# A change to a kernel

A Trainium2 kernel in Tile for eight cores. Each change is traced through the code before it is run; then its result is given, and at the end why.

## The inputs

From the reference program:

~~~python
kernel_name = 'mk_cond_seq_d1_seqx_r4_8a4a62'
~~~

The reference program's inputs, by name, type and shape, before any split over the cores:

~~~text
x: bfloat16 [16, 256, 256]
cond_1024: bfloat16 [16, 256]
L0_cond_adaln_mamba_w: bfloat16 [256, 768]
L0_cond_adaln_mamba_b: bfloat16 [768]
L0_cond_adaln_mlp_w: bfloat16 [256, 768]
L0_cond_adaln_mlp_b: bfloat16 [768]
L0_cond_mlp_w1: bfloat16 [256, 512]
L0_cond_mlp_w2: bfloat16 [256, 512]
L0_cond_mlp_w3: bfloat16 [512, 256]
L0_cond_fwd_in_w: bfloat16 [256, 1024]
L0_cond_fwd_xproj_w: bfloat16 [512, 640]
L0_cond_fwd_dt_bias: bfloat16 [512]
L0_cond_fwd_A_log: bfloat16 [512, 64]
L0_cond_fwd_D: bfloat16 [512]
L0_cond_fwd_out_w: bfloat16 [512, 256]
L0_cond_bwd_in_w: bfloat16 [256, 1024]
L0_cond_bwd_xproj_w: bfloat16 [512, 640]
L0_cond_bwd_dt_bias: bfloat16 [512]
L0_cond_bwd_A_log: bfloat16 [512, 64]
L0_cond_bwd_D: bfloat16 [512]
L0_cond_bwd_out_w: bfloat16 [512, 256]
~~~

## The kernel

This version passes the check below. Lines that stand in the diff are not repeated here, as marked.

~~~python
# ... lines 1 to 4 stand in the diff
ACTF = mybir.ActivationFunctionType
ENG = mybir.EngineType
EPS = 1e-5
PRE = "L0_cond_"
DIRS = ("fwd", "bwd")
# ... lines 10 to 16 stand in the diff
def kernel(tc, ins, outs):
# ... lines 18 to 27 stand in the diff
        ones = cp.tile([1, 128], BF, name="ones")
        nc.gpsimd.memset(IJ[:], 0.0)
        def diag(ap, n, base, step):
            nc.gpsimd.affine_select(out=ap, in_=ap, pattern=[[step, n]], compare_op=ALU.not_equal, fill=1.0, base=base, channel_multiplier=1)
        diag(IJ[:, 0, :], 128, 0, -1)
        diag(IJ[:, 1, 0:64], 64, -63, 1)
        diag(IJ[:, 1, 64:128], 64, -127, 1)
        diag(IJ[:, 2, 64:128], 64, 0, -1)
        diag(IJ[:, 2, 0:64], 64, -64, -1)
        nc.gpsimd.memset(M32[:], 0.0)
        for l in range(4):
            diag(M32[:], 32, -32 * l, -1)
        nc.gpsimd.memset(M64[:], 0.0)
# ... lines 41 to 51 stand in the diff
            dtX[d] = cp.tile([128, 8, L], BF, name=f"dtX_{d}")
            Ut[d] = cp.tile([128, 4, 512], BF, name=f"Ut_{d}")
# ... lines 54 to 65 stand in the diff
            rs = pool.tile([128, 4], F32, name=f"rs_{name}")
            xn = pool.tile([128, 4, 256], BF, name=f"xn_{name}")
            for k in range(4):
# ... lines 69 to 322 stand in the diff
        ):
            def tmisc():
                return ps2.tile([128, 512], F32, name="tmisc")
            w1 = tp.tile([128, 2, 512], BF, name="w1")
            w2 = tp.tile([128, 2, 512], BF, name="w2")
            w3 = tp.tile([128, 4, 256], BF, name="w3")
            nc.sync.dma_start(out=w1[:], in_=W["mlp_w1"].rearrange("(k p) n -> p k n", p=128))
            nc.sync.dma_start(out=w2[:], in_=W["mlp_w2"].rearrange("(k p) n -> p k n", p=128))
            nc.sync.dma_start(out=w3[:], in_=W["mlp_w3"].rearrange("(k p) n -> p k n", p=128))
            for f, d in enumerate(DIRS):
                yg[d] = tp.tile([128, 4, T], BF, name=f"yg_{d}")
                for tb in range(4):
                    ps = tmisc()
                    for dg in range(4):
                        o = ps[:, dg * 128:(dg + 1) * 128]
                        nc.tensor.matmul(o, lhsT=ysb[d][:, tb, dg * 128:(dg + 1) * 128], rhs=IJ[:, (2, 0)[f], :], start=True, stop=False)
                        nc.tensor.matmul(o, lhsT=dD[d][:, dg, :], rhs=xs[d][:, dg, tb * 128:(tb + 1) * 128], start=False, stop=True)
                    s = slice(tb * 128, (tb + 1) * 128)
                    nc.vector.tensor_tensor(out=yg[d][:, :, s], in0=ps[:].rearrange("p (g t) -> p g t", g=4), in1=sz[d][:, :, s], op=ALU.mult)
            ob = tp.tile([128, 4, 256], BF, name="ob")
            for k in range(4):
                ps = tmisc()
                for dg in range(4):
                    nc.tensor.matmul(ps[:, :256], lhsT=yg["bwd"][:, dg, k * 128:(k + 1) * 128], rhs=ow["bwd"][:, dg, :], start=(dg == 0), stop=(dg == 3))
                nc.vector.tensor_copy(out=ob[:, k, :], in_=ps[:, :256])
            x1 = tp.tile([128, 4, 256], F32, name="x1")
            for k in range(4):
                ps = tmisc()
                nc.tensor.matmul(ps[:, :256], lhsT=IJ[:, 1, :], rhs=ob[:, 3 - k, :], start=True, stop=False)
                for dg in range(4):
                    nc.tensor.matmul(ps[:, :256], lhsT=yg["fwd"][:, dg, k * 128:(k + 1) * 128], rhs=ow["fwd"][:, dg, :], start=False, stop=(dg == 3))
                nc.vector.tensor_tensor(out=x1[:, k, :], in0=ps[:, :256], in1=g1[:], op=ALU.mult)
                nc.vector.tensor_tensor(out=x1[:, k, :], in0=x1[:, k, :], in1=xt[:, k, :], op=ALU.add)
            xn2 = layernorm(tp, x1, "ln2")
            h2T = tp.tile([128, 2, 4, 128], BF, name="h2T")
            for dm in range(2):
                ps = tmisc()
                for tb in range(4):
                    nc.tensor.matmul(ps[:, tb * 128:(tb + 1) * 128], lhsT=xn2[:, tb, dm * 128:(dm + 1) * 128], rhs=IJ[:, 0, :], start=True, stop=True)
                for bp in range(2):
                    s = slice(bp * 64, bp * 64 + 64)
                    nc.vector.tensor_scalar(out=h2T[:, dm, :, s], in0=ps[:].rearrange("p (k t) -> p k t", k=4)[:, :, s], scalar1=m2[:, 2 + dm, bp:bp + 1], scalar2=m2[:, dm, bp:bp + 1], op0=ALU.mult, op1=ALU.add)
            gT = tp.tile([128, 4, T], BF, name="gT")
            for m in range(4):
                p1 = tmisc()
                for k in range(2):
                    nc.tensor.matmul(p1[:], lhsT=w1[:, k, m * 128:(m + 1) * 128], rhs=h2T[:, k].rearrange("p a b -> p (a b)"), start=(k == 0), stop=(k == 1))
                sg1 = tp.tile([128, T], BF, name="sg1", bufs=2)
                nc.scalar.activation(out=sg1[:], in_=p1[:], func=ACTF.Silu)
                p2 = tmisc()
                for k in range(2):
                    nc.tensor.matmul(p2[:], lhsT=w2[:, k, m * 128:(m + 1) * 128], rhs=h2T[:, k].rearrange("p a b -> p (a b)"), start=(k == 0), stop=(k == 1))
                nc.vector.tensor_tensor(out=gT[:, m, :], in0=p2[:], in1=sg1[:], op=ALU.mult)
            fin = tp.tile([128, 4, 256], BF, name="fin")
            for k in range(4):
                ps = tmisc()
                for m in range(4):
                    nc.tensor.matmul(ps[:, :256], lhsT=gT[:, m, k * 128:(k + 1) * 128], rhs=w3[:, m, :], start=(m == 0), stop=(m == 3))
                ft = tp.tile([128, 256], F32, name="ft", bufs=2)
                nc.vector.tensor_tensor(out=ft[:], in0=ps[:, :256], in1=g2[:], op=ALU.mult)
                nc.vector.tensor_tensor(out=fin[:, k, :], in0=ft[:], in1=x1[:, k, :], op=ALU.add)
            every = tp.tile([128, 8, 1024], BF, name="every")
            with tc.collective(replica_groups=[list(range(8))], shared_outs=[every[:]], sems=1) as cc:
                (recv,) = cc.sems
                cc.remote_dma_broadcast_einops(every[:], fin[:].rearrange("p k d -> p (k d)"), remote_sem=recv, repeat="R p f -> S p R f")
                cc.wait_inc(recv, 16, acquire=[every[:]])
            for r in range(8):
                for bp in range(2):
                    eng = (nc.sync, nc.scalar)[(r + bp) % 2]
                    eng.dma_start(out=out[2 * r + 1 - bp].rearrange("(k p) d -> p k d", p=64), in_=every[bp * 64:bp * 64 + 64, r, :].rearrange("p (k d) -> p k d", k=4))
~~~

## The check

Each version is built for the chip and then run in the instruction-level simulator with its race detector on. The run must end, and the outputs must be finite and agree with the reference within bounds. A version can fail by a data race, a semaphore race, a deadlock, NaN or inf, wrong values, a read of memory that it has not written, or a refusal by the build. The simulator fills memory that was never written with NaN and refuses most reads of bytes that still belong to an earlier tile. Tile gives a tile its slot at its first write; tiles of one tag take their slots in the order in which the code first writes them, while other ready work may be reordered; a deadlock over slots is found when the kernel is built. The race detector takes semaphore waits and drains, with what follows from them, as order. Queue order serves between TensorE's matmuls and transposes, except in the row-tile case below; on another engine it does not order a compute instruction's write after an earlier compute instruction's read, whatever the distance. It also counts as data races, when nothing orders them, two engines on one PSUM bank and 32-partition quadrant, reads included; two matmuls from different row tiles of one tiling mode into one bank and quadrant; and two Pool instructions in which different Q7 cores both read or both write the same 16 partitions, the cores being counted from each operand's start partition. A wait on an engine's compute instruction covers its earlier compute instructions. Most reads of SBUF or PSUM bytes last written under another tensor's name are refused, padding included.

## Change 1, to the kernel above

~~~diff
--- before.py
+++ after.py
@@ -1,4 +1,4 @@
-from concourse import bass, mybir
+from concourse import mybir
 BF = mybir.dt.bfloat16
 F32 = mybir.dt.float32
 ALU = mybir.AluOpType
@@ -10,7 +10,6 @@
 T = 512
 L = 256
 TC = 8
-NCH = L // TC
 def input_shard_spec():
     ax = ("core_a", "core_b", "hbm")
     return {"x": (ax, None, None), "cond_1024": (ax, None)}
@@ -18,10 +17,7 @@
     nc = tc.nc
     W = {k[len(PRE):]: v[:] for k, v in ins.items() if k.startswith(PRE)}
     x, cond, out = ins["x"][:], ins["cond_1024"][:], outs[0][:]
-    with (
-        tc.sbuf_pool(name="const", bufs=1) as cp,
-        tc.tile_pool(name="dram", bufs=1, space=bass.MemoryType.DRAM) as dp,
-    ):
+    with tc.sbuf_pool(name="const", bufs=1) as cp:
         IJ = cp.tile([128, 3, 128], BF, name="IJ")
         M32 = cp.tile([128, 32], BF, name="M32")
         M64 = cp.tile([128, 64], BF, name="M64")
@@ -41,11 +37,11 @@
         for l in range(2):
             diag(M64[:], 64, -64 * l, -1)
         nc.gpsimd.memset(ones[:], 1.0)
+        mhalf = cp.tile([128, 4], F32, name="mhalf")
+        nc.gpsimd.memset(mhalf[:], -0.5)
         xt = cp.tile([128, 4, 256], BF, name="xt")
-        for bp in range(2):
-            nc.sync.dma_start(out=xt[bp * 64:bp * 64 + 64], in_=x[1 - bp].rearrange("(k p) d -> p k d", p=64))
         ow, dD = {}, {}
-        xs, sz, dtX, Ut, Ax, dcb, yg, ysb, CT = {}, {}, {}, {}, {}, {}, {}, {}, {}
+        xs, sz, dtX, Ut, Ax, dcb, yg, ysb, CT, bc = {}, {}, {}, {}, {}, {}, {}, {}, {}, {}
         for d in DIRS:
             xs[d] = cp.tile([128, 4, T], BF, name=f"xs_{d}")
             sz[d] = cp.tile([128, 4, T], BF, name=f"sz_{d}")
@@ -54,12 +50,13 @@
             Ax[d] = cp.tile([128, 2, 8, 64], BF, name=f"Ax_{d}")
             dcb[d] = cp.tile([128, 4, 64], BF, name=f"dcb_{d}")
             CT[d] = cp.tile([128, L], BF, name=f"CT_{d}")
+            bc[d] = cp.tile([128, 4, 128], BF, name=f"bc_{d}")
             ysb[d] = cp.tile([128, 4, 512], BF, name=f"ysb_{d}")
-            nc.gpsimd.memset(Ax[d][:], 0.0)
+            dD[d] = cp.tile([128, 4, 128], BF, name=f"dD_{d}")
+            ow[d] = cp.tile([128, 4, 256], BF, name=f"ow_{d}")
         g1 = cp.tile([128, 256], F32, name="g1")
         g2 = cp.tile([128, 256], F32, name="g2")
         m2 = cp.tile([128, 4, 2], F32, name="m2")
-        bxd = dp.tile([2, 4, 2, 128, 32 * 64], BF, name="bxd")
         def layernorm(pool, src, name):
             st = pool.tile([128, 4, 6], F32, name=f"st_{name}")
             mv = pool.tile([128, 4, 2], F32, name=f"mv_{name}")
@@ -69,254 +66,344 @@
                 nc.vector.bn_stats(out=st[:, k, :], in_=src[:, k, :])
                 nc.vector.bn_aggr(out=mv[:, k, :], in_=st[:, k, :])
             nc.vector.tensor_scalar(out=rs[:], in0=mv[:, :, 1], scalar1=EPS, scalar2=None, op0=ALU.add)
-            nc.scalar.activation(out=rs[:], in_=rs[:], func=ACTF.Ln)
-            nc.scalar.activation(out=rs[:], in_=rs[:], func=ACTF.Exp, scale=-0.5)
+            nc.gpsimd.tensor_tensor(out=rs[:], in0=rs[:], in1=mhalf[:], op=ALU.pow)
             for k in range(4):
                 nc.vector.tensor_scalar(out=xn[:, k, :], in0=src[:, k, :], scalar1=mv[:, k, 0:1], scalar2=rs[:, k:k + 1], op0=ALU.subtract, op1=ALU.mult)
             return xn
+        CH = [2, 2, 4] + [TC] * (L // TC - 1)
+        CT0 = [sum(CH[:c]) for c in range(len(CH))]
+        CHUNK = [c for c, n in enumerate(CH) for _ in range(n)]
+        ORDER = [(c, f, g0, r) for c, n in enumerate(CH) for f in range(2) for g0 in range(0, 8, 16 // n) for r in range(2)]
+        Bx, E, A, Y, H, TMP, Cx = {}, {}, {}, {}, {}, {}, {}
         with (
-            tc.sbuf_pool(name="pre", bufs=1) as pp,
-            tc.psum_pool(name="psP", bufs=6) as ps0,
+            tc.sbuf_pool(name="early", bufs=1) as ep,
+            tc.psum_pool(name="psA", bufs=2) as psA,
+            tc.manual_schedule(engines={ENG.PE, ENG.DVE, ENG.Activation, ENG.Pool}),
         ):
-            def misc():
-                return ps0.tile([128, 512], F32, name="misc")
-            zero = pp.tile([128, 2048], BF, name="zero")
-            nc.vector.memset(zero[:], 0.0)
-            for di in range(2):
-                nc.gpsimd.dma_start(out=bxd[di].rearrange("a h p f -> p (a h) f"), in_=zero[:].unsqueeze(1).to_broadcast([128, 8, 2048]))
-            cT = pp.tile([128, 2, 2], BF, name="cT")
-            for k in range(2):
-                for bp in range(2):
-                    nc.scalar.dma_start(out=cT[:, k, bp:bp + 1], in_=cond[1 - bp, k * 128:(k + 1) * 128].unsqueeze(1))
-            adw, adb, inw, xpw, alog, dtb, Dk = {}, {}, {}, {}, {}, {}, {}
-            for s in ("mamba", "mlp"):
-                adw[s] = pp.tile([128, 2, 768], BF, name=f"adw_{s}")
-                nc.scalar.dma_start(out=adw[s][:], in_=W[f"adaln_{s}_w"].rearrange("(k p) n -> p k n", p=128))
-                adb[s] = pp.tile([1, 768], BF, name=f"adb_{s}")
-                nc.scalar.dma_start(out=adb[s][:], in_=W[f"adaln_{s}_b"].unsqueeze(0))
-            for d in DIRS:
-                inw[d] = pp.tile([128, 2, 1024], BF, name=f"inw_{d}")
-                nc.sync.dma_start(out=inw[d][:], in_=W[f"{d}_in_w"].rearrange("(k p) n -> p k n", p=128))
-                xpw[d] = pp.tile([128, 4, 640], BF, name=f"xpw_{d}")
-                nc.sync.dma_start(out=xpw[d][:], in_=W[f"{d}_xproj_w"].rearrange("(k p) n -> p k n", p=128))
-                alog[d] = pp.tile([128, 8, 64], BF, name=f"alog_{d}")
-                for r in range(2):
+            emitted = 0
+            def make_B(d, tb, h, lo, hi, eng):
+                if lo == 0:
+                    Bx[d, tb, h] = ep.tile([128, 32, 64], BF, name=f"Bx_{d}", bufs=2)
+                n = hi - lo
+                eng.tensor_tensor(out=Bx[d, tb, h][:, lo:hi], in0=bc[d][:, tb, 0:64].unsqueeze(1).to_broadcast([128, n, 64]), in1=M64[:, 32 * h + lo:32 * h + hi].unsqueeze(2).to_broadcast([128, n, 64]), op=ALU.mult)
+            def put_C(d, tb, h):
+                view = Cx[d, h][:].rearrange("p (t s) -> p t s", s=65)[:, :, 32 * h]
+                t0 = tb * 64 + h * 32
+                nc.gpsimd.tensor_copy(out=view, in_=CT[d][:, t0:t0 + 32])
+            def make_E(d, c, eng):
+                e = E[d, c] = ep.tile([128, 8, TC, 32], BF, name=f"E_{d}", bufs=2)
+                n, t0 = CH[c], CT0[c]
+                eng.tensor_tensor(out=e[:, :, 0:n], in0=dtX[d][:, :, t0:t0 + n].unsqueeze(3).to_broadcast([128, 8, n, 32]), in1=M32[:].unsqueeze(1).unsqueeze(1).to_broadcast([128, 8, n, 32]), op=ALU.mult)
+            def bank():
+                nonlocal emitted
+                if emitted >= len(ORDER):
+                    return
+                c, f, g0, r = ORDER[emitted]
+                emitted += 1
+                d, n = DIRS[f], CH[c]
+                G = 16 // n
+                if g0 == 0 and r == 0:
+                    A[d, c] = ep.tile([128, TC, 512], BF, name=f"A_{d}", bufs=3)
+                ag = psA.tile([128, 512], F32, name="arg")
+                R = slice(r * 64, r * 64 + 64)
+                for g in range(G):
                     for b in range(2):
-                        nc.scalar.dma_start(out=alog[d][(2 * r + b) * 32:(2 * r + b + 1) * 32], in_=W[f"{d}_A_log"].rearrange("(g r p) s -> r p g s", r=2, p=32)[r])
-                dtb[d] = pp.tile([128, 4], BF, name=f"dtb_{d}")
-                nc.scalar.dma_start(out=dtb[d][:], in_=W[f"{d}_dt_bias"].rearrange("(k p) -> p k", p=128))
-                Dk[d] = pp.tile([128, 4], BF, name=f"Dk_{d}")
-                nc.scalar.dma_start(out=Dk[d][:], in_=W[f"{d}_D"].rearrange("(k p) -> p k", p=128))
-                dD[d] = cp.tile([128, 4, 128], BF, name=f"dD_{d}")
-                ow[d] = cp.tile([128, 4, 256], BF, name=f"ow_{d}")
-                nc.sync.dma_start(out=ow[d][:], in_=W[f"{d}_out_w"].rearrange("(k p) n -> p k n", p=128))
-            def modvec(s, m):
+                        nc.tensor.matmul(ag[b * 64:b * 64 + 64, g * 32 * n:(g + 1) * 32 * n], lhsT=Ax[d][R, b, g0 + g, :], rhs=E[d, c][R, g0 + g, 0:n].rearrange("p t e -> p (t e)"), start=True, stop=True)
+                o = A[d, c][:, 0:n].rearrange("p t (g r e) -> p g t r e", g=8, r=2)[:, g0:g0 + G, :, r, :]
+                nc.scalar.activation(out=o, in_=ag[:].rearrange("p (g t e) -> p g t e", g=G, t=n), func=ACTF.Exp, scale=-1.0)
+                if g0 + G == 8 and r == 1 and c + 2 < len(CH):
+                    make_E(d, c + 2, nc.gpsimd)
+            with (
+                tc.sbuf_pool(name="pre", bufs=1) as pp,
+                tc.psum_pool(name="psP", bufs=6) as ps0,
+            ):
+                def misc():
+                    return ps0.tile([128, 512], F32, name="misc")
+                def load(eng, dst, src):
+                    eng.dma_start(out=dst, in_=src)
+                def kp(w):
+                    return w.rearrange("(k p) n -> p k n", p=128)
+                adw, inw, xpw, alog, dtb, Dk, adT, adr = {}, {}, {}, {}, {}, {}, {}, {}
+                c2 = pp.tile([2, 256], BF, name="c2")
+                for s in ("mamba", "mlp"):
+                    adw[s] = pp.tile([128, 2, 768], BF, name=f"adw_{s}")
+                    adT[s] = pp.tile([128, 4], BF, name=f"adT_{s}")
+                    adr[s] = pp.tile([1, 256], BF, name=f"adr_{s}")
+                for d in DIRS:
+                    inw[d] = pp.tile([128, 2, 1024], BF, name=f"inw_{d}")
+                    xpw[d] = pp.tile([128, 4, 640], BF, name=f"xpw_{d}")
+                    alog[d] = pp.tile([128, 4, 64], BF, name=f"alog_{d}")
+                    dtb[d] = pp.tile([128, 4], BF, name=f"dtb_{d}")
+                    Dk[d] = pp.tile([128, 4], BF, name=f"Dk_{d}")
+                load(nc.sync, xt[0:64], x[1].rearrange("(k p) d -> p k d", p=64))
+                load(nc.scalar, xt[64:128], x[0].rearrange("(k p) d -> p k d", p=64))
+                load(nc.scalar, c2[:], cond)
+                load(nc.sync, adw["mamba"][:], kp(W["adaln_mamba_w"]))
+                load(nc.scalar, adT["mamba"][:], W["adaln_mamba_b"][0:512].rearrange("(k p) -> p k", p=128))
+                for d in DIRS:
+                    load(nc.sync, alog[d][:], kp(W[f"{d}_A_log"]))
+                    load(nc.scalar, dtb[d][:], W[f"{d}_dt_bias"].rearrange("(k p) -> p k", p=128))
+                for d in DIRS:
+                    load(nc.sync, inw[d][:], kp(W[f"{d}_in_w"]))
+                for d in DIRS:
+                    load(nc.sync, xpw[d][:], kp(W[f"{d}_xproj_w"]))
+                for d in DIRS:
+                    load(nc.sync, Dk[d][:], W[f"{d}_D"].rearrange("(k p) -> p k", p=128))
+                load(nc.sync, adw["mlp"][:], kp(W["adaln_mlp_w"]))
+                load(nc.sync, adT["mlp"][:], W["adaln_mlp_b"][0:512].rearrange("(k p) -> p k", p=128))
+                for s in ("mamba", "mlp"):
+                    load(nc.sync, adr[s][:], W[f"adaln_{s}_b"][512:768].unsqueeze(0))
+                for d in DIRS:
+                    load(nc.sync, ow[d][:], kp(W[f"{d}_out_w"]))
+                wz = ysb["fwd"][:, 0, :]
+                nc.vector.memset(wz, 0.0)
                 ps = misc()
-                for c in range(4):
-                    o = ps[:, 2 * c:2 * c + 2]
-                    for k in range(2):
-                        nc.tensor.matmul(o, lhsT=adw[s][:, k, c * 128:(c + 1) * 128], rhs=cT[:, k, :], start=(k == 0), stop=False)
-                    nc.tensor.matmul(o, lhsT=adb[s][:, c * 128:(c + 1) * 128], rhs=ones[:, 0:2], start=False, stop=True)
-                pv = ps[:, 0:8].rearrange("p (c b) -> p c b", c=4)
-                nc.vector.tensor_copy(out=m[:, 0:2, :], in_=pv[:, 0:2, :])
-                nc.vector.tensor_scalar(out=m[:, 2:4, :], in0=pv[:, 2:4, :], scalar1=1.0, scalar2=None, op0=ALU.add)
-            cB = pp.tile([128, 2, 128], BF, name="cB")
-            def gate(s, g):
+                for _ in range(14):
+                    nc.tensor.matmul(ps[:], lhsT=ysb["fwd"][:, 0, 0:128], rhs=wz, start=True, stop=True)
+                S = pp.tile([128, 2, 2, 128], BF, name="S")
+                nc.gpsimd.memset(S[:], 0.0)
+                for jj in range(2):
+                    for b in range(2):
+                        nc.gpsimd.tensor_copy(out=S[:, jj, b, :].rearrange("p (r c e) -> p r c e", r=2, c=2)[:, :, b, :], in_=IJ[:, 0, jj * 64:jj * 64 + 64].rearrange("p (r e) -> p r e", r=2))
+                st = pp.tile([128, 4, 6], F32, name="st")
+                mv = pp.tile([128, 4, 2], F32, name="mv")
+                rs = pp.tile([128, 4], F32, name="rs")
+                xn = pp.tile([128, 4, 256], BF, name="xn")
+                for k in range(4):
+                    nc.vector.bn_stats(out=st[:, k, :], in_=xt[:, k, :])
+                    nc.vector.bn_aggr(out=mv[:, k, :], in_=st[:, k, :])
+                nc.vector.tensor_scalar(out=rs[:], in0=mv[:, :, 1], scalar1=EPS, scalar2=None, op0=ALU.add)
+                nc.gpsimd.tensor_tensor(out=rs[:], in0=rs[:], in1=mhalf[:], op=ALU.pow)
+                cT = pp.tile([128, 2, 2], BF, name="cT")
+                cB = pp.tile([128, 2, 2, 64], BF, name="cB")
                 ps = misc()
                 for k in range(2):
-                    nc.tensor.matmul(ps[:, :256], lhsT=cB[:, k, :], rhs=adw[s][:, k, 512:768], start=(k == 0), stop=False)
-                nc.tensor.matmul(ps[:, :256], lhsT=ones[:], rhs=adb[s][:, 512:768], start=False, stop=True)
-                nc.vector.tensor_copy(out=g[:], in_=ps[:, :256])
-            m1 = pp.tile([128, 4, 2], F32, name="m1")
-            modvec("mamba", m1)
-            xn = layernorm(pp, xt, "ln1")
-            hT = {d: pp.tile([128, 2, 4, 2, 64], BF, name=f"hT_{d}") for d in DIRS}
-            for tb in range(4):
-                for dm in range(2):
-                    ps = misc()
-                    nc.tensor.matmul(ps[:, :256], lhsT=xn[:, tb, dm * 128:(dm + 1) * 128], rhs=IJ[:, 0:2, :].rearrange("p a b -> p (a b)"), start=True, stop=True)
-                    for f, d in enumerate(DIRS):
-                        for bp in range(2):
-                            nc.vector.tensor_scalar(out=hT[d][:, dm, (tb, 3 - tb)[f], bp, :], in0=ps[:, f * 128 + bp * 64:f * 128 + bp * 64 + 64], scalar1=m1[:, 2 + dm, bp:bp + 1], scalar2=m1[:, dm, bp:bp + 1], op0=ALU.mult, op1=ALU.add)
-            for d in DIRS:
-                for m in range(8):
+                    nc.tensor.matmul(ps[:, 2 * k:2 * k + 2], lhsT=c2[:, k * 128:(k + 1) * 128], rhs=IJ[0:2, 2, 64:66], start=True, stop=True)
+                for bp in range(2):
+                    nc.vector.tensor_copy(out=cT[:, :, bp], in_=ps[:, 0:4].rearrange("p (k b) -> p k b", k=2)[:, :, 1 - bp])
+                def modvec(s, m):
+                    ps = misc()
+                    for c in range(4):
+                        o = ps[:, 2 * c:2 * c + 2]
+                        for k in range(2):
+                            nc.tensor.matmul(o, lhsT=adw[s][:, k, c * 128:(c + 1) * 128], rhs=cT[:, k, :], start=(k == 0), stop=(k == 1))
+                    pv = ps[:, 0:8].rearrange("p (c b) -> p c b", c=4)
+                    nc.vector.tensor_tensor(out=m[:], in0=pv, in1=adT[s][:].unsqueeze(2).to_broadcast([128, 4, 2]), op=ALU.add)
+                    nc.vector.tensor_scalar(out=m[:, 2:4, :], in0=m[:, 2:4, :], scalar1=1.0, scalar2=None, op0=ALU.add)
+                def gate(s, g):
+                    ps = misc()
+                    for k in range(2):
+                        nc.tensor.matmul(ps[:, :256], lhsT=cB[:, k].rearrange("p b i -> p (b i)"), rhs=adw[s][:, k, 512:768], start=(k == 0), stop=False)
+                    nc.tensor.matmul(ps[:, :256], lhsT=ones[:], rhs=adr[s][:], start=False, stop=True)
+                    nc.scalar.activation(out=g[:], in_=ps[:, :256], func=ACTF.Copy)
+                def inproj(d, m, silu):
                     ps = misc()
                     for k in range(2):
                         nc.tensor.matmul(ps[:], lhsT=inw[d][:, k, m * 128:(m + 1) * 128], rhs=hT[d][:, k].rearrange("p a b t -> p (a b t)"), start=(k == 0), stop=(k == 1))
-                    nc.scalar.activation(out=(xs if m < 4 else sz)[d][:, m % 4, :], in_=ps[:], func=ACTF.Silu)
-            for di, d in enumerate(DIRS):
-                u = pp.tile([128, 4, T], BF, name=f"u_{d}")
-                dt = pp.tile([128, 4, T], BF, name=f"dt_{d}")
-                for m in range(4):
+                    if silu:
+                        nc.scalar.activation(out=xs[d][:, m, :], in_=ps[:], func=ACTF.Silu)
+                    else:
+                        nc.vector.tensor_copy(out=sz[d][:, m - 4, :], in_=ps[:])
+                u = {d: pp.tile([128, 4, T], BF, name=f"u_{d}") for d in DIRS}
+                dt = {d: pp.tile([128, 4, T], BF, name=f"dt_{d}") for d in DIRS}
+                Ae = {d: pp.tile([128, 4, 64], BF, name=f"Ae_{d}") for d in DIRS}
+                def softplus(d, m):
                     ps = misc()
                     for k in range(4):
                         nc.tensor.matmul(ps[:], lhsT=xpw[d][:, k, m * 128:(m + 1) * 128], rhs=xs[d][:, k, :], start=(k == 0), stop=(k == 3))
-                    v = pp.tile([128, T], F32, name="v", bufs=2)
-                    nc.vector.tensor_scalar(out=v[:], in0=ps[:], scalar1=dtb[d][:, m:m + 1], scalar2=30.0, op0=ALU.add, op1=ALU.min)
-                    nc.scalar.activation(out=v[:], in_=v[:], func=ACTF.Exp)
-                    nc.scalar.activation(out=v[:], in_=v[:], func=ACTF.Ln, bias=1.0)
-                    nc.vector.scalar_tensor_tensor(out=dt[:, m, :], in0=ps[:], scalar=dtb[d][:, m:m + 1], in1=v[:], op0=ALU.add, op1=ALU.max)
-                    nc.vector.tensor_tensor(out=u[:, m, :], in0=dt[:, m, :], in1=xs[d][:, m, :], op=ALU.mult)
+                    nc.scalar.activation(out=dt[d][:, m, :], in_=ps[:], func=ACTF.Softplus, bias=dtbf[d][:, m:m + 1])
+                    nc.gpsimd.tensor_tensor(out=u[d][:, m, :], in0=dt[d][:, m, :], in1=xs[d][:, m, :], op=ALU.mult)
+                def permute(d, dg):
+                    ps = misc()
+                    tok = dt[d][:, dg, :].rearrange("p (k b i) -> p k b i", k=4, b=2)
                     for jj in range(2):
-                        for r in range(2):
-                            for b in range(2):
-                                nc.sync.dma_start(
-                                    out=dtX[d][(2 * r + b) * 32:(2 * r + b + 1) * 32, 2 * m + jj].rearrange("p (k i) -> p k i", k=4),
-                                    in_=dt[(2 * jj + r) * 32:(2 * jj + r + 1) * 32, m].rearrange("p (k b i) -> p k b i", k=4, b=2)[:, :, 1 - b, :])
-                bc = pp.tile([128, 4, 128], BF, name=f"bc_{d}")
-                ps = misc()
-                for tb in range(4):
-                    for k in range(4):
-                        nc.tensor.matmul(ps[:, tb * 128:(tb + 1) * 128], lhsT=xs[d][:, k, tb * 128:(tb + 1) * 128], rhs=xpw[d][:, k, 512:640], start=(k == 0), stop=(k == 3))
-                nc.vector.tensor_copy(out=bc[:].rearrange("p a b -> p (a b)"), in_=ps[:])
-                for bp in range(2):
+                        for b in range(2):
+                            nc.tensor.matmul(ps[:, jj * 256:(jj + 1) * 256], lhsT=S[:, jj, b, :], rhs=tok[:, :, 1 - b, :], start=(b == 0), stop=(b == 1))
+                    o = dtX[d][:, 2 * dg:2 * dg + 2, :].rearrange("p g t -> p (g t)")
+                    nc.vector.tensor_copy(out=o, in_=ps[:])
+                def spread_A(d):
+                    nc.scalar.activation(out=Ae[d][:], in_=alog[d][:], func=ACTF.Exp)
+                    for b in range(2):
+                        ps = misc()
+                        for jj in range(2):
+                            nc.tensor.matmul(ps[:, jj * 256:(jj + 1) * 256], lhsT=S[:, jj, b, :], rhs=Ae[d][:].rearrange("p g s -> p (g s)"), start=True, stop=True)
+                        nc.scalar.activation(out=Ax[d][:, b].rearrange("p (g j) s -> p j g s", j=2), in_=ps[:].rearrange("p (j g s) -> p j g s", j=2, g=4), func=ACTF.Copy)
+                def bc_tok(d):
+                    ps = misc()
+                    for tb in range(4):
+                        for k in range(4):
+                            nc.tensor.matmul(ps[:, tb * 128:(tb + 1) * 128], lhsT=xs[d][:, k, tb * 128:(tb + 1) * 128], rhs=xpw[d][:, k, 512:640], start=(k == 0), stop=(k == 3))
+                    nc.vector.tensor_copy(out=bc[d][:].rearrange("p a b -> p (a b)"), in_=ps[:])
+                def c_state(d):
+                    ps = misc()
+                    for b in range(2):
+                        for k in range(4):
+                            nc.tensor.matmul(ps[b * 64:(b + 1) * 64, 0:L], lhsT=xpw[d][:, k, 576:640], rhs=xs[d][:, k, :].rearrange("p (k b i) -> p k b i", k=4, b=2)[:, :, 1 - b, :], start=(k == 0), stop=(k == 3))
+                    nc.vector.tensor_copy(out=CT[d][:], in_=ps[:, 0:L])
+                def u_tok(d, tb, act=True):
+                    ps = misc()
+                    for m in range(4):
+                        nc.tensor.matmul(ps[:, m * 128:(m + 1) * 128], lhsT=u[d][:, m, tb * 128:(tb + 1) * 128], rhs=IJ[:, 0, :], start=True, stop=True)
+                    if act:
+                        nc.scalar.activation(out=Ut[d][:, tb, :], in_=ps[:], func=ACTF.Copy)
+                    else:
+                        nc.vector.tensor_copy(out=Ut[d][:, tb, :], in_=ps[:])
+                def cb_diag(d):
+                    prod = ysb[d][:, 1, :].bitcast(F32).rearrange("p (k s) -> p k s", k=4)
+                    cb = pp.tile([128, 4], F32, name="cb")
+                    nc.vector.tensor_tensor(out=prod, in0=bc[d][:, :, 0:64], in1=bc[d][:, :, 64:128], op=ALU.mult)
+                    nc.vector.tensor_reduce(out=cb[:], in_=prod, axis=mybir.AxisListType.X, op=ALU.add)
+                    nc.vector.tensor_tensor(out=dcb[d][:], in0=M64[:].unsqueeze(1).to_broadcast([128, 4, 64]), in1=cb[:].unsqueeze(2).to_broadcast([128, 4, 64]), op=ALU.mult)
+                for f, d in enumerate(DIRS):
+                    spread_A(d)
+                for d in DIRS:
                     for h in range(2):
-                        p0 = bp * 64 + h * 32
+                        Cx[d, h] = ep.tile([128, 32 * 65], BF, name=f"Cx_{d}{h}")
+                        nc.gpsimd.memset(Cx[d, h][:], 0.0)
+                m1 = pp.tile([128, 4, 2], F32, name="m1")
+                dtbf = {}
+                for d in DIRS:
+                    dtbf[d] = pp.tile([128, 4], F32, name=f"dtbf_{d}")
+                    nc.vector.tensor_copy(out=dtbf[d][:], in_=dtb[d][:])
+                modvec("mamba", m1)
+                hT = {d: pp.tile([128, 2, 4, 2, 64], BF, name=f"hT_{d}") for d in DIRS}
+                for k in range(4):
+                    nc.vector.tensor_scalar(out=xn[:, k, :], in0=xt[:, k, :], scalar1=mv[:, k, 0:1], scalar2=rs[:, k:k + 1], op0=ALU.subtract, op1=ALU.mult)
+                for f, d in enumerate(DIRS):
+                    for dm in range(2):
+                        ps = misc()
                         for tb in range(4):
-                            dst = bxd[di, tb, h, p0:p0 + 32, 0:64]
-                            dst = bass.AP(dst.tensor, dst.offset, [[32 * 64 + 64, 32], [1, 64]])
-                            nc.sync.dma_start(out=dst, in_=bc[p0:p0 + 32, tb, 0:64])
-                prod = pp.tile([128, 4, 64], F32, name="prod")
-                cb = pp.tile([128, 4], F32, name="cb")
-                nc.vector.tensor_tensor(out=prod[:], in0=bc[:, :, 0:64], in1=bc[:, :, 64:128], op=ALU.mult)
-                nc.vector.tensor_reduce(out=cb[:], in_=prod[:], axis=mybir.AxisListType.X, op=ALU.add)
-                for tb in range(4):
-                    nc.vector.tensor_scalar(out=dcb[d][:, tb, :], in0=M64[:], scalar1=cb[:, tb:tb + 1], scalar2=None, op0=ALU.mult)
-                ps = misc()
-                for b in range(2):
-                    for k in range(4):
-                        nc.tensor.matmul(ps[b * 64:(b + 1) * 64, 0:L], lhsT=xpw[d][:, k, 576:640], rhs=xs[d][:, k, :].rearrange("p (k b i) -> p k b i", k=4, b=2)[:, :, 1 - b, :], start=(k == 0), stop=(k == 3))
-                nc.vector.tensor_copy(out=CT[d][:], in_=ps[:, 0:L])
-                for tb in range(4):
-                    ps = misc()
+                            o = (tb, 3 - tb)[f]
+                            nc.tensor.matmul(ps[:, o * 128:(o + 1) * 128], lhsT=xn[:, tb, dm * 128:(dm + 1) * 128], rhs=IJ[:, f, :], start=True, stop=True)
+                        for bp in range(2):
+                            o = hT[d][:, dm, :, bp, :]
+                            i_ = ps[:].rearrange("p (k b i) -> p k b i", k=4, b=2)[:, :, bp, :]
+                            if bp == 0:
+                                nc.vector.tensor_scalar(out=o, in0=i_, scalar1=m1[:, 2 + dm, bp:bp + 1], scalar2=m1[:, dm, bp:bp + 1], op0=ALU.mult, op1=ALU.add)
+                            else:
+                                nc.scalar.activation(out=o, in_=i_, func=ACTF.Identity, scale=m1[:, 2 + dm, bp:bp + 1], bias=m1[:, dm, bp:bp + 1])
+                for d in DIRS:
                     for m in range(4):
-                        nc.tensor.matmul(ps[:, m * 128:(m + 1) * 128], lhsT=u[:, m, tb * 128:(tb + 1) * 128], rhs=IJ[:, 0, :], start=True, stop=True)
-                    nc.vector.tensor_copy(out=Ut[d][:, tb, :], in_=ps[:])
-                Ae = pp.tile([128, 8, 64], BF, name="Ae")
-                nc.scalar.activation(out=Ae[:], in_=alog[d][:], func=ACTF.Exp)
-                for r in range(2):
+                        inproj(d, m, True)
+                for m in range(4):
+                    softplus("fwd", m)
+                bc_tok("fwd")
+                for m in range(4):
+                    softplus("bwd", m)
+                    permute("fwd", m)
+                make_E("fwd", 0, nc.vector)
+                bc_tok("bwd")
+                for m in range(4):
+                    permute("bwd", m)
+                make_E("bwd", 0, nc.vector)
+                for _ in range(4):
+                    bank()
+                for d in DIRS:
+                    make_B(d, 0, 0, 0, 8, nc.vector)
+                    u_tok(d, 0, False)
+                for d in DIRS:
+                    c_state(d)
+                for d in DIRS:
+                    make_E(d, 1, nc.vector)
+                for _ in range(4):
+                    bank()
+                for d in DIRS:
+                    cb_diag(d)
+                for d in DIRS:
+                    make_B(d, 0, 0, 8, 32, nc.gpsimd)
+                    for h in range(2):
+                        put_C(d, 0, h)
+                for tb in range(1, 4):
+                    for d in DIRS:
+                        u_tok(d, tb, d == "fwd")
+                        bank()
+                for m in range(4, 8):
+                    for d in DIRS:
+                        inproj(d, m, False)
+                    bank()
+                nc.gpsimd.tensor_copy(out=cB[:], in_=cT[:].unsqueeze(3).to_broadcast([128, 2, 2, 64]))
+                gate("mamba", g1)
+                gate("mlp", g2)
+                modvec("mlp", m2)
+                for d in DIRS:
+                    make_B(d, 0, 1, 0, 32, nc.gpsimd)
+                    nc.gpsimd.tensor_tensor(out=dD[d][:], in0=IJ[:, 0:1, :].to_broadcast([128, 4, 128]), in1=Dk[d][:].unsqueeze(2).to_broadcast([128, 4, 128]), op=ALU.mult)
+            with (
+                tc.sbuf_pool(name="scan", bufs=1, reuse_waits="tile") as sp,
+                tc.psum_pool(name="psS", bufs=2, reuse_waits="tile") as ps1,
+            ):
+                def outer(d, t):
+                    H[d, t] = ps1.tile([128, 512], F32, name=f"H_{d}")
+                    tb, tt = divmod(t, 64)
+                    h, i = divmod(tt, 32)
                     for b in range(2):
-                        q = slice((2 * r + b) * 32, (2 * r + b + 1) * 32)
-                        nc.vector.tensor_copy(out=Ax[d][q, b], in_=Ae[q])
-                for dg in range(4):
-                    nc.vector.tensor_scalar(out=dD[d][:, dg, :], in0=IJ[:, 0, :], scalar1=Dk[d][:, dg:dg + 1], scalar2=None, op0=ALU.mult)
-            nc.vector.tensor_copy(out=cB[:].rearrange("p k (b i) -> p k b i", b=2), in_=cT[:].unsqueeze(3).to_broadcast([128, 2, 2, 64]))
-            gate("mamba", g1)
-            gate("mlp", g2)
-            modvec("mlp", m2)
-        with (
-            tc.sbuf_pool(name="scan", bufs=1, reuse_waits="tile") as sp,
-            tc.psum_pool(name="psS", bufs=2, reuse_waits="tile") as ps1,
-        ):
-            Cx = {}
-            for d in DIRS:
-                for h in range(2):
-                    Cx[d, h] = sp.tile([128, 32 * 65], BF, name=f"Cx_{d}{h}")
-                    nc.vector.memset(Cx[d, h][:], 0.0)
-            Bx, E, A, Y, H, TMP = {}, {}, {}, {}, {}, {}
-            def load_half(d, tb, h):
-                Bx[d, tb, h] = sp.tile([128, 32, 64], BF, name=f"Bx_{d}", bufs=2)
-                nc.sync.dma_start(out=Bx[d, tb, h][:].rearrange("p t s -> p (t s)"), in_=bxd[DIRS.index(d), tb, h])
-                view = Cx[d, h][:].rearrange("p (t s) -> p t s", s=65)[:, :, 32 * h]
-                t0 = tb * 64 + h * 32
-                nc.vector.tensor_copy(out=view, in_=CT[d][:, t0:t0 + 32])
-            def make_E(d, c):
-                e = sp.tile([128, 8, TC, 32], BF, name=f"E_{d}", bufs=2)
-                E[d, c] = e
-                eng = nc.vector if c == 0 else nc.gpsimd
-                eng.tensor_tensor(out=e[:], in0=dtX[d][:, :, c * TC:(c + 1) * TC].unsqueeze(3).to_broadcast([128, 8, TC, 32]), in1=M32[:].unsqueeze(1).unsqueeze(1).to_broadcast([128, 8, TC, 32]), op=ALU.mult)
-            def bank(k):
-                d = DIRS[k % 2]
-                c, j = divmod(k // 2, 8)
-                q, r = divmod(j, 2)
-                if c >= NCH:
-                    return
-                if j == 0:
-                    A[d, c] = sp.tile([128, TC, 512], BF, name=f"A_{d}", bufs=3)
-                ag = ps1.tile([128, 512], F32, name="arg")
-                R = slice(r * 64, r * 64 + 64)
-                for g in range(2):
-                    for b in range(2):
-                        nc.tensor.matmul(ag[b * 64:b * 64 + 64, g * 256:(g + 1) * 256], lhsT=Ax[d][R, b, 2 * q + g, :], rhs=E[d, c][R, 2 * q + g].rearrange("p t e -> p (t e)"), start=True, stop=True)
-                o = A[d, c][:].rearrange("p t (g r e) -> p g t r e", g=8, r=2)[:, 2 * q:2 * q + 2, :, r, :]
-                nc.scalar.activation(out=o, in_=ag[:].rearrange("p (g t e) -> p g t e", g=2, t=TC), func=ACTF.Exp, scale=-1.0)
-                if j == 7 and c + 2 < NCH:
-                    make_E(d, c + 2)
-            def outer(d, t):
-                H[d, t] = ps1.tile([128, 512], F32, name=f"H_{d}")
-                tb, tt = divmod(t, 64)
-                h, i = divmod(tt, 32)
-                for b in range(2):
-                    q = slice((1 - b) * 64, (1 - b) * 64 + 64)
-                    nc.tensor.matmul(H[d, t][b * 64:b * 64 + 64, :], lhsT=Bx[d, tb, h][q, i, :], rhs=Ut[d][q, tb, :], start=True, stop=(t == 0))
-            def cbterm(d, tb):
-                Y[d, tb] = ps1.tile([128, 512], F32, name=f"Y_{d}", bufs=1)
-                for b in range(2):
-                    q = slice((1 - b) * 64, (1 - b) * 64 + 64)
-                    p = b ^ (d == "bwd")
-                    nc.tensor.matmul(Y[d, tb][p * 64:p * 64 + 64, :], lhsT=dcb[d][q, tb, :], rhs=Ut[d][q, tb, :], start=True, stop=False)
-            def cterm(d, t):
-                tb, tt = divmod(t, 64)
-                h, i = divmod(tt, 32)
-                sw = d == "bwd"
-                if t > 0:
-                    for b in range(2):
-                        q = slice(b * 64, b * 64 + 64)
-                        p = b ^ sw
-                        nc.tensor.matmul(Y[d, tb][p * 64:p * 64 + 64, :], lhsT=Cx[d, h][q, i * 64:(i + 1) * 64], rhs=TMP.pop((d, t, b))[q, :], start=False, stop=(tt == 63))
-                if tt == 63:
-                    nc.scalar.activation(out=ysb[d][:, tb, :], in_=Y[d, tb][:], func=ACTF.Copy)
-                if tt % 32 == 31 and tb + 1 < 4:
-                    load_half(d, tb + 1, h)
-            LEAD = 28
-            with tc.manual_schedule(engines={ENG.PE, ENG.DVE, ENG.Activation, ENG.Pool}):
-                for d in DIRS:
-                    make_E(d, 0)
-                for d in DIRS:
-                    make_E(d, 1)
-                for d in DIRS:
-                    for h in range(2):
-                        load_half(d, 0, h)
-                for k in range(LEAD):
-                    bank(k)
-                pend = {d: [] for d in DIRS}
-                hold = {d: 3 for d in DIRS}
-                for d in DIRS:
-                    cbterm(d, 0)
-                    outer(d, 1)
-                    outer(d, 0)
-                def drain(d, n):
-                    if hold[d] > 0:
-                        hold[d] -= 1
-                        if hold[d] == 3 and pend[d]:
-                            cbterm(d, pend[d][0] // 64)
+                        q = slice((1 - b) * 64, (1 - b) * 64 + 64)
+                        nc.tensor.matmul(H[d, t][b * 64:b * 64 + 64, :], lhsT=Bx[d, tb, h][q, i, :], rhs=Ut[d][q, tb, :], start=True, stop=(t == 0))
+                def cbterm(tb):
+                    for f, d in enumerate(DIRS):
+                        Y[d, tb] = ps1.tile([128, 512], F32, name=f"Y_{d}", bufs=1)
+                        for b in range(2):
+                            q = slice((1 - b) * 64, (1 - b) * 64 + 64)
+                            p = b ^ f
+                            nc.tensor.matmul(Y[d, tb][p * 64:p * 64 + 64, :], lhsT=dcb[d][q, tb, :], rhs=Ut[d][q, tb, :], start=True, stop=False)
+                def cterm(t, b):
+                    tb, tt = divmod(t, 64)
+                    h, i = divmod(tt, 32)
+                    q = slice(b * 64, b * 64 + 64)
+                    for f, d in enumerate(DIRS):
+                        p = b ^ f
+                        nc.tensor.matmul(Y[d, tb][p * 64:p * 64 + 64, :], lhsT=Cx[d, h][q, i * 64:(i + 1) * 64], rhs=TMP[d, t][q, :], start=False, stop=(tt == 63))
+                    if b == 1:
                         return
-                    for _ in range(n):
-                        if not pend[d]:
+                    if tt == 63:
+                        for d in DIRS:
+                            nc.scalar.activation(out=ysb[d][:, tb, :], in_=Y[d, tb][:], func=ACTF.Copy)
+                    if tt % 32 == 31 and tb + 1 < 4:
+                        for d in DIRS:
+                            make_B(d, tb + 1, h, 0, 32, nc.gpsimd)
+                            put_C(d, tb + 1, h)
+                LEAD = 4
+                cbterm(0)
+                for t in (1, 0):
+                    for d in DIRS:
+                        outer(d, t)
+                pend = [(t, b) for t in range(1, L) for b in (1, 0)]
+                hold = 4
+                def drain(t):
+                    nonlocal hold
+                    if hold > 0:
+                        hold -= 1
+                        if hold == 4:
+                            cbterm(pend[0][0] // 64)
+                        return
+                    for _ in range(2 if pend and pend[0][0] < t - 1 else 1):
+                        if not pend or pend[0][0] >= t:
                             return
-                        t = pend[d].pop(0)
-                        cterm(d, t)
-                        if t % 64 == 63:
-                            hold[d] = 5
+                        ct, b = pend.pop(0)
+                        cterm(ct, b)
+                        if ct % 64 == 63 and b == 0:
+                            hold = 8
                             return
                 for t in range(1, L):
                     for f, d in enumerate(DIRS):
-                        tmp = sp.tile([128, 512], BF, name=f"tmp_{d}", bufs=10)
+                        tmp = TMP[d, t] = sp.tile([128, 512], BF, name=f"tmp_{d}", bufs=8)
                         c, i = divmod(t, TC)
                         nc.vector.tensor_tensor(out=tmp[:], in0=H[d, t - 1][:], in1=A[d, c][:, i, :], op=ALU.mult)
-                        TMP[d, t, 0] = TMP[d, t, 1] = tmp
                         if t + 1 < L:
                             if t + 2 < L:
                                 outer(d, t + 1)
                             for b in range(2):
                                 q = slice(b * 64, b * 64 + 64)
                                 nc.tensor.matmul(H[d, t][q, :], lhsT=IJ[q, 0, b * 64:b * 64 + 64], rhs=tmp[q, :], start=False, stop=True)
-                        bank(LEAD + 2 * t + f - 2)
-                        drain(d, 2 if len(pend[d]) > 1 else 1)
-                        pend[d].append(t)
-                for _ in range(9):
-                    for d in DIRS:
-                        drain(d, 2)
+                        drain(t)
+                        need = 2 * CT0[min(CHUNK[t] + 1, len(CH) - 1)]
+                        for _ in range(2 if emitted < need + LEAD else 1):
+                            if emitted < 2 * t + 40:
+                                bank()
+                while pend:
+                    drain(L + 1)
+                for d in DIRS:
+                    nc.scalar.activation(out=sz[d][:], in_=sz[d][:], func=ACTF.Silu)
         with (
             tc.sbuf_pool(name="tail", bufs=1, reuse_waits="tile") as tp,
             tc.psum_pool(name="psT", bufs=6, reuse_waits="tile") as ps2,
~~~

### Trace

1. Hunks, in order.
- Imports and constants: `bass` and `NCH` go. The DRAM pool `dp` and tile `bxd` go with them.
- Const pool: adds `mhalf` and `bc`, and the `cp.tile` lines of `dD` and `ow` move here from pre. It drops the `Ax` memset and moves the `xt` loads.
- `layernorm`: Ln and Exp become a Pool `pow` with `mhalf`.
- New tables `CH`, `CT0`, `CHUNK`, `ORDER`; chunks of uneven length.
- New pools `ep` (tags `Bx_`, `E_`, `A_`, `Cx_`) and `psA` (tag `arg`, 2 banks). `manual_schedule` over PE, DVE, Activation and Pool now wraps pre and scan.
- `make_B` replaces the DRAM spread; `bank` walks `ORDER`.
- Pre: matmuls with `S` replace the permuting DMAs, and Softplus replaces Exp and Ln. Some banks are emitted inside pre.
- Scan: `cterm` handles both directions, with new pacing; the final Silu on `sz` moves after the scan.

2. PSUM space. `psA` has 2 banks and `psP` 6. In scan, `H_fwd` 2, `H_bwd` 2, `Y_fwd` 1 and `Y_bwd` 1 make 6. Total 8 of 8.

3. SBUF space is near the limit, so in bytes per partition.
- cp: 1248 for the small tiles, xt 2048, xs, sz, dtX and Ut 32768, Ax 4096, dcb and CT 2048, bc 2048, ysb 8192, dD 2048, ow 4096, g1 and g2 2048, m2 32: 60672.
- ep: Bx 16384, E 16384, A 49152, Cx 16640: 98560.
- pre: c2 512, adw 6144, adT 64, adr 1024, inw 8192, xpw 10240, alog 1024, dtb and Dk 128, S 1024, st, mv and rs 160, xn 2048, cT 32, cB 512, u and dt 16384, Ae 1024, cb, m1 and dtbf 128, hT 4096: 52736.
- Sum 211968. The Trainium skill gives about 208 KiB usable, so it fits with less than 1 KiB to spare.

4. Operands. `make_B` and `make_E` on Pool read `bc`, `M64`, `dtX` and `M32`, all SBUF. `put_C` on Pool reads `CT`, SBUF. The PSUM reads of pre go to `nc.vector` or `nc.scalar`. The Trainium skill bars GpSimd from PSUM, and no new Pool line touches it.

5. Removed initialisation. The old `Ax` memset covered zeros between the two `b` halves. Now `spread_A` writes `Ax[d][:, b]` for both `b` on all 128 partitions, and the zeros come from `S`, cleared by its memset. Every byte is written before `bank` reads it.

6. Chunk tables by hand. `CH = [2, 2, 4, 8, 8, ...]`, 3 + 31 = 34 entries, sum 256. `CT0 = 0, 2, 4, 8, 16, ...`. In `ORDER`, n=2 gives step 8, so one `g0`, two `r`, two `f`: 4 banks. n=4 gives 8 banks and n=8 gives 16. Banks 0–3 are chunk 0, 4–7 chunk 1, 8–15 chunk 2, and bank 16 opens chunk 3 with f=0.

7. What a bank writes. `o = A[d, c][:, 0:n]...` fills only n time rows of a tile of `TC` = 8. Chunk 0 holds t=0,1 in rows 0,1; chunk 1 holds t=2,3.

8. What the scan reads. `c, i = divmod(t, TC)` followed by `in1=A[d, c][:, i, :]`. At t=1 this is chunk 0 row 1, correct. At t=2 it is chunk 0 row 2, which no bank writes; it should have been chunk 1 row 0. At t=8 it takes chunk 1 row 0, which holds t=2. At t=255 it takes chunk 31 row 7, although `CH` runs to chunk 33. `CHUNK` and `CT0` serve only the pacing here. So the read is wrong from t=2 on, and of unwritten rows. Whether the simulator reaches that read depends on the slots.

9. Lifetime of `A["fwd", 0]`. By step 8 its accessors include the DVE multiplies of t=1 to t=7. Tag `A_fwd` has `bufs=3`, so `A["fwd", 3]` takes the slot of `A["fwd", 0]`, freed only after the t=7 multiply.

10. When `A["fwd", 3]` is first written. Banks emitted in pre: 4 after `make_E("bwd", 0)`, 4 after the second `make_E` pair, 6 in the `u_tok` loop, 4 in the `inproj` loop for m=4..7. That is 18, banks 0–17. Bank 16 follows m=6. Its Exp on Activation is the first write of `A["fwd", 3]` and must wait for the t=7 multiply. Bank 17 writes the same tile and sits behind it on Activation.

11. Could this wait be met? `arg` has two slots. Banks 16 and 17 hold both until their Exps run. In scan at t=1, f=0, after `drain(t)`: `need = 2 * CT0[1]` = 4, and `emitted` 18 is not below 8, so one call; 18 < 42 lets it through. Bank 18's matmul goes onto the PE order there and needs the slot of bank 16.

12. Cycle. PE at bank 18 waits for Exp 16. Exp 16 waits for the DVE multiply of t=7 on `A["fwd", 0]`. That multiply reads `H["fwd", 6]`, whose identity matmul is emitted at t=6, after bank 18 on PE. `manual_schedule` names `ENG.PE` and `ENG.Activation`, so neither may run its later work first. The cycle is closed.

13. Is the cycle an artefact of the pacing alone? With chunk 0 last read at t=1, Exp 16 would wait only for the t=1 multiply, ahead of bank 18 in program order, and the `arg` slot would come free. The longer lifetime from `divmod(t, TC)` is what closes it.

14. Remaining places. `cb_diag` puts `prod` into `ysb[d][:, 1, :]`: 512 bf16 viewed as 256 fp32, 4 × 64, which fits. `TMP` with 8 slots is paced by `drain`; `hold` is 8 `drain` calls at a block end, and its exact margin is not needed for the finding. The first `cbterm(0)` precedes every `cterm`.

15. Ranking. Two faults come from one line: a slot cycle that is certain under the fixed engine orders, and a read of unwritten rows at t=2. The cycle is found when the kernel is built, before any simulated read. The forecast is a deadlock, with the unwritten read as the next most likely report.

Verdict before the run: it deadlocks (chance of passing: 3 in 100).

### Result

The version deadlocked.

~~~text
concourse.bass_interp.DeadlockException: Deadlock detected!
Tile A_fwd_875 (needed by I-881, InstActivation from kernel.py::113) is waiting for a slot of tag 'A_fwd' (without tag= or offset=, a tile's tag is its name) of pool 'early' (bufs=3); all of that tag's slots are held by A_fwd_519, A_fwd_637, A_fwd_735.
Tile E_fwd_1034 (needed by I-1035, InstTensorTensor from kernel.py::96) is waiting for a slot of tag 'E_fwd' (without tag= or offset=, a tile's tag is its name) of pool 'early' (bufs=2); all of that tag's slots are held by E_fwd_674, E_fwd_794.
If the tiles on a line above must be live at the same time, raise bufs= for their tag or give some of them another tag.
Core 0, ins I-895, InstActivation from kernel.py::113 deadlocked waiting for instruction I-881, InstActivation from kernel.py::113 to start in instruction I-895
Core 0, ins I-901, InstActivation from kernel.py::198 deadlocked waiting for instruction I-895, InstActivation from kernel.py::113 to start in instruction I-901
Core 0, ins I-906, InstActivation from kernel.py::198 deadlocked waiting for instruction I-901, InstActivation from kernel.py::198 to start in instruction I-906
Core 0, ins I-924, BassTilePoolBoundary (release boundary of pool psP) from kernel.py::118 deadlocked waiting for instruction I-901, InstActivation from kernel.py::198 to complete in instruction I-924
Core 0, ins I-924, BassTilePoolBoundary (release boundary of pool psP) from kernel.py::118 deadlocked waiting for instruction I-906, InstActivation from kernel.py::198 to complete in instruction I-924
Core 0, ins I-924, BassTilePoolBoundary (release boundary of pool psP) from kernel.py::118 deadlocked waiting for instruction I-9179, BassTileRelease from test.py::544 to start in instruction I-924
Core 0, ins I-924, BassTilePoolBoundary (release boundary of pool psP) from kernel.py::118 deadlocked waiting for instruction I-9178, BassTileRelease from test.py::544 to start in instruction I-924
[cut]
~~~

## Trying a fix

Steps 9 to 12 found this: A_fwd_875 is A["fwd", 3], wanted by Exp I-881 of bank 16; A_fwd_519, A_fwd_637 and A_fwd_735 are chunks 0 to 2. The scan's divmod(t, TC) expects one tile per eight times, so those chunks must share A[d, 0].

~~~diff
--- before.py
+++ after.py
@@ -103,6 +103,7 @@
                 d, n = DIRS[f], CH[c]
                 G = 16 // n
-                if g0 == 0 and r == 0:
-                    A[d, c] = ep.tile([128, TC, 512], BF, name=f"A_{d}", bufs=3)
+                ac, ai = divmod(CT0[c], TC)
+                if g0 == 0 and r == 0 and ai == 0:
+                    A[d, ac] = ep.tile([128, TC, 512], BF, name=f"A_{d}", bufs=3)
                 ag = psA.tile([128, 512], F32, name="arg")
                 R = slice(r * 64, r * 64 + 64)
@@ -110,5 +111,5 @@
                     for b in range(2):
                         nc.tensor.matmul(ag[b * 64:b * 64 + 64, g * 32 * n:(g + 1) * 32 * n], lhsT=Ax[d][R, b, g0 + g, :], rhs=E[d, c][R, g0 + g, 0:n].rearrange("p t e -> p (t e)"), start=True, stop=True)
-                o = A[d, c][:, 0:n].rearrange("p t (g r e) -> p g t r e", g=8, r=2)[:, g0:g0 + G, :, r, :]
+                o = A[d, ac][:, ai:ai + n].rearrange("p t (g r e) -> p g t r e", g=8, r=2)[:, g0:g0 + G, :, r, :]
                 nc.scalar.activation(out=o, in_=ag[:].rearrange("p (g t e) -> p g t e", g=G, t=n), func=ACTF.Exp, scale=-1.0)
                 if g0 + G == 8 and r == 1 and c + 2 < len(CH):
~~~

Chunks 0, 1 and 2 fill rows 0-1, 2-3 and 4-7 of one tile, so bank 16 takes a second slot and the scan reads written rows. Changing only the scan's index would leave Exp 16 waiting for t=1 ahead of the gate copies, whose PSUM banks the scan needs. SBUF totals stay the same. Banks 16 to 31 are emitted by the end of t=7, exactly in time. Later pacing or values remain the risk. Chance of passing: 86 in 100.

The patched version passed the check.

The run confirms that sharing `A[d, 0]` ends the slot cycle and gives right values; the patched version was not run on a chip. The patch cures both faults: `A["fwd", 1]` of bank 16 finds a free slot, and the scan's `divmod` now finds the rows it wants. "must share A[d, 0]" holds while the scan keeps its `divmod`; by the code, indexing the scan by `CHUNK` and `CT0` and holding back banks 16 and 17 would also serve, with pacing recounted. All 18 early banks stay; no part of the change or overlap is given up.

## Why change 1 failed

A slot is freed by its tile's last accessor, here a reader, and an engine under `manual_schedule` keeps program order; both rest on the code and the message. The rest of the chain is this. The `ACTF.Copy` lines of the two `gate` calls, I-901 and I-906, queue on Activation behind the Exp of bank 16, and the `psP` boundary I-924 waits for both. The scan's `psS` tiles need those PSUM banks, and each multiply that could free the slot reads `H` from `psS`. The stuck `E_fwd` line is likely a consequence.

Eighteen banks before the scan are harmful only while each short chunk takes a whole tile. With chunks 0 to 2 in one tile, they open two tiles per direction at most.

Before the change, the chunks were equal and `LEAD = 28` banks came to 14 per direction, two tiles of three. They were also issued in the scan, after pre had closed.

On a chip. The build stops while the instructions are being ordered, so no program exists and nothing reaches a chip.

The trace in hindsight. Steps 9 and 10 decided it: 18 banks, three slots, Exp 16 held by a scan multiply. The space sum and bank counts recount correctly.

Step 13 is false: "Exp 16 would wait only for the t=1 multiply ... and the `arg` slot would come free". That multiply too reads `H` from `psS`, whose banks wait for the gate copies queued after Exp 16. Hence "The longer lifetime from `divmod(t, TC)` is what closes it" is false: by the code, correct indexing in the scan alone would still deadlock (not run).

Step 15's "Two faults come from one line" is false of the `divmod` line, which the patched version leaves as it is. Both come from `bank()` giving each uneven chunk a tile of its own, together with the scan's `divmod` for the unwritten read and the 18 early calls for the deadlock. Step 12's PE cycle is not in the part of the message that is printed.

The unwritten-row read of step 8 was never reported, because the build stopped first; the patched version removes it.

To carry over. When work that fills a rotating tag is hoisted before the pool boundary of its consumer under a fixed engine order, count the tiles opened there against `bufs=` and check which instructions of the closing pool queue behind the one that must wait. When chunks become uneven, check that writer and reader still divide time into tiles in the same way.
